# Graph network layer with edge messages, then two graph convolutions

A Trainium2 kernel in raw Bass, and a series of changes to it. Each change is traced through the code, then its result is given.

The kernel builds a table of node rows and then, in `message_pass`, treats the edges in groups of eight tiles of 128. For each group the GpSimd queue gathers table rows into one of four slots of `rows`, the tensor engine forms the edge part in PSUM, and the vector engine joins both and computes a variance. Two steps later the rows are scaled into one of two halves of `hid`, tiles 0 to 3 by the vector engine alone and tiles 4 to 7 by the scalar engine's `multiply` followed by the vector engine's `shift`; the scalar engine then applies GELU. A one-hot matmul sums the messages in a window of 64 nodes, which is loaded, added to and stored back. Explicit semaphores with running counts order the engines; the convolution passes use the same ring of four groups.

## The inputs

The reference program's inputs, by name, type and shape:

~~~text
x: float32 [12500, 128]
src: int32 [412500]
dst: int32 [412500]
edge_attr_32: float32 [412500, 32]
L0_gnn_W1: float32 [160, 256]
L0_gnn_b1: float32 [256]
L0_gnn_g1: float32 [256]
L0_gnn_be1: float32 [256]
L0_gnn_W2: float32 [256, 128]
L0_gnn_b2: float32 [128]
L0_gnn_Wu: float32 [256, 128]
L0_gnn_bu: float32 [128]
L0_gnn_gu: float32 [128]
L0_gnn_beu: float32 [128]
L1_gnn_W0: float32 [128, 128]
L1_gnn_b0: float32 [128]
L1_gnn_g0: float32 [128]
L1_gnn_be0: float32 [128]
L1_gnn_W1: float32 [128, 128]
L1_gnn_b1: float32 [128]
L1_gnn_g1: float32 [128]
L1_gnn_be1: float32 [128]
~~~

## The kernel

This version passes the check below. Parts that the changes do not touch are left out, as marked.

~~~python
import concourse.bass as bass
from concourse import mybir
from contextlib import ExitStack
F32 = mybir.dt.float32
I32 = mybir.dt.int32
ALU = mybir.AluOpType
ACT = mybir.ActivationFunctionType
AX = mybir.AxisListType
P = 128
TG = 8
GE = TG * P
WIN = 64
WIN_SHIFT = 6
RING = 4
CHUNK = 2
NC_CH = TG // CHUNK
DVE_CH = NC_CH // 2
D = 128
ED = 32
H = 256
TV = H + ED
TR = 320
HC = H + 1
QK = P // ED
EPS = 1e-5
NEWTON = 2 + 3 * 3
NB = 7
def wait_for(engine, sem, count):
    if isinstance(count, int) and count <= 0:
        return
    engine.wait_ge(sem, count)
def carry(engine, sem):
    engine.sem_inc(sem, 1)
def ring_steps(engine, n, step):
    for k in range(RING):
        step(k, 0, k)
    with engine.Fori(1, n // RING) as i:
        for k in range(RING):
            step(i * RING + k, i, k)
# ... lines 40 to 60 left out
def semaphores(nc, m, prefix, names):
    for n in names:
        if f"{prefix}_{n}" not in m["sems"]:
            m["sems"][f"{prefix}_{n}"] = nc.alloc_semaphore(name=f"{prefix}_{n}")
    return [m["sems"][f"{prefix}_{n}"] for n in names]
# ... lines 66 to 77 left out
def prepare(nc, sh, a, m):
    with ExitStack() as ctx:
        def sb(name, shape, dt=F32):
            return ctx.enter_context(nc.sbuf_tensor(name, shape, dt))
# ... lines 82 to 98 left out
        turned = ctx.enter_context(nc.psum_tensor("prep_turned", [P, 12, P], F32))
        prods = ctx.enter_context(nc.psum_tensor("prep_prods", [P, 512], F32))
        (loaded_w, loaded_dst, zero_set, cleared, made, centred, turned_ok, copied, prods_ok, folded,
         range_ok, chain, range_out, range_in) = semaphores(nc, m, "prep", [
            "loaded_w", "loaded_dst", "zero_set", "cleared", "made", "centred", "turned", "copied", "prods",
            "folded", "range", "chain", "range_out", "range_in"])
# ... lines 105 to 131 left out
        def _(act):
            act.wait_ge(zero_set, 1)
            acc, *conv_acc = m["acc"]
            for r in range(0, sh.NT, 4):
                k = min(4, sh.NT - r)
                act.dma_start(acc[r * P:(r + k) * P, :].rearrange("(p k) c -> p (k c)", p=P),
                              zeros[:, 0:k * HC]).then_inc(zeroed, 16)
            act.dma_start(acc[sh.NP:sh.ACC, :], zeros[0:WIN, 0:HC]).then_inc(zeroed, 16)
            for other in conv_acc:
                act.dma_start(other[sh.NP:sh.ACC, :], zeros[0:WIN, 0:D]).then_inc(zeroed, 16)
        @block.gpsimd
        def _(pool):
            nc.gpsimd.memset(zeros[:, :], 0.0).then_inc(zero_set, 1)
            nc.gpsimd.memset(m["ident"][:, :], 0.0).then_inc(cleared, 1)
            pool.wait_ge(cleared, 1)
            nc.gpsimd.affine_select(out=m["ident"][:, :], in_=m["ident"][:, :], compare_op=ALU.not_equal, fill=1.0,
                                    base=0, pattern=[[-1, P]], channel_multiplier=1).then_inc(made, 1)
            nc.gpsimd.iota(iota_i[:, :], pattern=[[1, WIN]], base=0, channel_multiplier=0).then_inc(made, 1)
            nc.gpsimd.memset(m["wm"][:, :, :], 0.0).then_inc(made, 1)
            nc.gpsimd.memset(m["expo"][:, :], -0.5).then_inc(made, 1)
        @block.vector
        def _(dve):
            count = [0]
            def link(ins):
                count[0] += 1
                ins.then_inc(chain, 1)
                dve.wait_ge(chain, count[0])
            dve.wait_ge(loaded_dst, 32)
# ... lines 160 to 165 left out
            link(nc.vector.tensor_scalar(shifted[:, :], span[:, :], WIN_SHIFT, None, ALU.logical_shift_right))
            nc.vector.tensor_scalar(need[:, :], shifted[:, :], 1, None, ALU.add).then_inc(range_ok, 1)
            dve.wait_ge(made, 4)
            link(nc.vector.tensor_copy(m["iota"][:, :], iota_i[:, :]))
# ... lines 170 to 173 left out
            for j, (t, o) in enumerate(((w1x, m["w1c"]), (w1e, w1e), (m["b1b"], m["b1b"]))):
                nc.vector.tensor_scalar(o[:, :], t[:, :], mean[:, j:j + 1], None, ALU.add).then_inc(centred, 1)
            dve.wait_ge(turned_ok, 1)
            for r in range(3):
# ... lines 178 to 184 left out
            dve.wait_ge(prods_ok, 1)
            nc.vector.tensor_scalar(m["wtab"][:, H:TV], prods[:, 0:ED], 2.0 / H, None, ALU.mult).then_inc(folded, 1)
            nc.vector.tensor_scalar(m["btab"][:, H:TV], prods[:, ED:2 * ED], 2.0 / H, None, ALU.mult).then_inc(folded, 1)
            for q in range(QK):
                r = slice(q * ED, (q + 1) * ED)
# ... lines 190 to 215 left out
def node_table(nc, sh, a, m):
    with ExitStack() as ctx:
        def sb(name, shape, dt=F32):
            return ctx.enter_context(nc.sbuf_tensor(name, shape, dt))
# ... lines 220 to 222 left out
        ps_row = [ctx.enter_context(nc.psum_tensor(f"tab_ps_row{k}", [P, 512], F32)) for k in range(2)]
        ps_pc = [ctx.enter_context(nc.psum_tensor(f"tab_ps_pc{k}", [P, 512], F32)) for k in range(2)]
        x_in0, x_in1, multiplied, biased, squared, out0, out1, padded = semaphores(nc, m, "tab", [
            "x_in0", "x_in1", "multiplied", "biased", "squared", "row_out0", "row_out1", "padded"])
        x_in, row_out = [x_in0, x_in1], [out0, out1]
        block = ctx.enter_context(nc.Block())
        @block.sync
        def _(sp):
            def step(b, i, h):
                wait_for(sp, multiplied, b * NB - NB)
                carry(sp, m["went"][2])
                sp.dma_start(xt[:, h, :, :], a["xt"][:, bass.ds(b * (NB * P), NB * P)].rearrange(
                    "p (c n) -> p c n", n=P)).then_inc(x_in[h], 16)
            pair_steps(sp, sh.NT // NB, step)
            sp.wait_ge(m["acc_zeroed"], 16 * (-(-sh.NT // 4) + 3))
        @block.gpsimd
        def _(pool):
            nc.gpsimd.memset(row[:, :, :, TV + 1:TR], 0.0).then_inc(padded, 1)
        @block.tensor
        def _(pe):
            def step(c, i, j):
                h, k = j // NB, j % 2
                if j % NB == 0:
                    pe.wait_ge(x_in[h], i * 16 + 16)
                wait_for(pe, biased, c - 1)
                x = xt[:, h, j % NB, :]
                nc.tensor.matmul(ps_row[k][:, 0:TV], x, m["wtab"][:, :], start=True, stop=True)
                nc.tensor.matmul(ps_pc[k][:, 0:H], x, m["w1c"][:, :], start=True, stop=True).then_inc(multiplied, 1)
            tile_steps(pe, sh.NT, step)
        @block.vector
        def _(dve):
            def step(c, i, j):
                h, k = j // NB, j % 2
                dve.wait_ge(multiplied, c + 1)
                if j % NB == 0:
                    wait_for(dve, row_out[h], i * 16)
                wait_for(dve, squared, c - 1)
                nc.vector.tensor_tensor(row[:, h, j % NB, 0:TV], ps_row[k][:, 0:TV], m["btab"][:, :], ALU.add)
                nc.vector.tensor_tensor(pc[:, k, :], ps_pc[k][:, 0:H], m["b1b"][:, :], ALU.add).then_inc(biased, 1)
            tile_steps(dve, sh.NT, step)
# ... lines 263 to 265 left out
            def step(c, i, j):
                h, k = j // NB, j % 2
                act.wait_ge(biased, c + 1)
                nc.scalar.activation(pc[:, k, :], pc[:, k, :], ACT.Square, scale=H ** -0.5,
                                     accum_out=row[:, h, j % NB, TV:TV + 1]).then_inc(squared, 1)
                if j % NB == NB - 1:
                    act.wait_ge(squared, c + 1)
                    act.dma_start(m["table"][bass.ds((c - (NB - 1)) * P, NB * P), :].rearrange(
                        "(c p) r -> p c r", p=P), row[:, h, :, :]).then_inc(row_out[h], 16)
# ... lines 275 to 277 left out
def window_add(nc, ctx, sh, m, name, acc, width, summed, ps_sum):
    held = ctx.enter_context(nc.sbuf_tensor(f"{name}_window", [WIN, width], F32))
    win_in, win_out, added = semaphores(nc, m, "win", ["in", "out", "added"])
    def store(act, s):
        act.wait_ge(added, s + 1)
        carry(act, m["went"][1])
        low = nc.scalar.value_load(m["low"][0:1, bass.ds(s, 1)], min_val=0, max_val=sh.NP)
        act.dma_start(acc[bass.ds(low, WIN), :], held[:, :]).then_inc(win_out, 16)
    def load(act, s):
        wait_for(act, win_out, s * 16)
        carry(act, m["went"][1])
        low = nc.scalar.value_load(m["low"][0:1, bass.ds(s, 1)], min_val=0, max_val=sh.NP)
        act.dma_start(held[:, :], acc[bass.ds(low, WIN), :]).then_inc(win_in, 16)
    def add(dve, s, k):
        dve.wait_ge(summed, s + 1)
        dve.wait_ge(win_in, s * 16 + 16)
        nc.vector.tensor_tensor(held[:, :], held[:, :], ps_sum[k % 2][0:WIN, 0:width], ALU.add).then_inc(added, 1)
# ... lines 295 to 297 left out
def message_pass(nc, sh, a, m):
    with ExitStack() as ctx:
        def sb(name, shape, dt=F32):
            return ctx.enter_context(nc.sbuf_tensor(name, shape, dt))
        idx = sb("msg_idx", [P, RING * TG], I32)
        ea_t = sb("msg_ea_t", [P, RING, CHUNK, P])
        ea_n = sb("msg_ea_n", [P, RING, TG, ED])
        rows = sb("msg_rows", [P, RING, TG, TR])
        prod = sb("msg_prod", [P, TG, ED])
        dot = sb("msg_dot", [P, 2, TG])
        var = sb("msg_var", [P, 2, TG])
        half = sb("msg_half", [P, 2, TG])
        guess = sb("msg_guess", [P, 2, TG], I32)
        shifted = sb("msg_shifted", [P, 2, TG], I32)
        root = sb("msg_root", [P, 2, 2, TG])
        work = sb("msg_work", [P, 2, TG])
        rstd = sb("msg_rstd", [P, 2, TG])
        hid = sb("msg_hid", [P, 2, TG, HC])
        onehot = sb("msg_onehot", [P, 2, TG, WIN])
        ps_e = ctx.enter_context(nc.psum_tensor("msg_ps_e", [P, 2, CHUNK, 512], F32))
        ps_sum = [ctx.enter_context(nc.psum_tensor(f"msg_ps_sum{k}", [P, 512], F32)) for k in range(2)]
        edges_in = semaphores(nc, m, "msg", [f"edges_in{k}" for k in range(RING)])
        gathered = m["gathered"]
        (ea_done, joined, stat, var_ok, newton, multiplied, scaled, activated, placed, summed, ones_set) = own = semaphores(
            nc, m, "msg", ["ea_done", "joined", "stat", "var_ok", "newton", "multiplied", "scaled", "activated", "placed", "summed",
                             "ones_set"])
        store, load, add, stored, added, win_sems = window_add(nc, ctx, sh, m, "msg", m["acc"][0], HC, summed, ps_sum)
        block = ctx.enter_context(nc.Block())
        @block.sync
        def _(sp):
            def step(s, i, k):
                wait_for(sp, var_ok, s - (RING - 1))
                carry(sp, m["went"][2])
                sp.dma_start(idx[:, k * TG:(k + 1) * TG],
                             a["src"][bass.ds(s * P, P), :]).then_inc(edges_in[k], 16)
                sp.dma_start(ea_t[:, k, :, :], a["ea_t"][bass.ds(s * P, P), :].rearrange("p (c e) -> p c e", c=CHUNK)
                             ).then_inc(edges_in[k], 16)
                sp.dma_start(ea_n[:, k, :, :], a["ea_n"][bass.ds(s * P, P), :].rearrange("p (t d) -> p t d", t=TG)
                             ).then_inc(edges_in[k], 16)
            ring_steps(sp, sh.G, step)
        @block.gpsimd
        def _(pool):
            nc.gpsimd.memset(hid[:, :, :, H:HC], 1.0).then_inc(ones_set, 1)
            def step(s, i, k):
                pool.wait_ge(edges_in[k], i * 48 + 48)
                for t in range(TG):
                    if t in (0, TG // 2):
                        wait_for(pool, scaled, s * NC_CH - NC_CH * RING + (t // CHUNK + NC_CH // 2))
                        carry(pool, m["went"][0])
                    nc.gpsimd.indirect_dma_start(
                        rows[:, k, t, :], None, m["table"],
                        bass.IndirectOffsetOnAxis(idx[:, k * TG + t:k * TG + t + 1], axis=0)).then_inc(gathered[k][t], 16)
            ring_steps(pool, sh.G, step)
        @block.tensor
        def _(pe):
            def edge_part(s, i, k):
                pe.wait_ge(edges_in[k], i * 48 + 48)
                for c in range(NC_CH):
                    wait_for(pe, joined, s * NC_CH + (c - 1))
                    for j in range(CHUNK):
                        t = c * CHUNK + j
                        last = nc.tensor.matmul(ps_e[:, c % 2, j, 0:TV], ea_t[:, k, t // QK, :], m["wm"][:, t % QK, :],
                                                start=True, stop=True)
                    last.then_inc(ea_done, 1)
            def segment_sum(s, k):
                pe.wait_ge(placed, s + 1)
                wait_for(pe, added, s - 1)
                for c in range(NC_CH):
                    pe.wait_ge(activated, s * NC_CH + (c + 1))
                    for t in range(c * CHUNK, (c + 1) * CHUNK):
                        last = nc.tensor.matmul(ps_sum[k][0:WIN, 0:HC], onehot[:, k, t, :], hid[:, k, t, :],
                                                start=(t == 0), stop=(t == TG - 1))
                last.then_inc(summed, 1)
            def step(s, i, k):
                edge_part(s, i, k)
                if not isinstance(s, int) or s >= 3:
                    segment_sum(s - 3, (k - 3) % 2)
# ... lines 375 to 379 left out
        def _(dve):
            def join(s, i, k, c):
                for t in range(c * CHUNK, (c + 1) * CHUNK):
                    dve.wait_ge(gathered[k][t], i * 16 + 16)
                dve.wait_ge(ea_done, s * NC_CH + (c + 1))
                r = rows[:, k, c * CHUNK:(c + 1) * CHUNK, 0:TV]
                nc.vector.tensor_tensor(r, r, ps_e[:, c % 2, :, 0:TV], ALU.add).then_inc(joined, 1)
            def var_products(s, i, k):
                dve.wait_ge(edges_in[k], i * 48 + 48)
                dve.wait_ge(joined, s * NC_CH + NC_CH)
                nc.vector.tensor_tensor(prod[:, :, :], rows[:, k, :, H:TV], ea_n[:, k, :, :], ALU.mult).then_inc(stat, 1)
            def var_dot(s):
                dve.wait_ge(stat, s * 3 + 1)
                nc.vector.tensor_reduce(dot[:, 0, :], prod[:, :, :], AX.X, ALU.add).then_inc(stat, 1)
            def var_row(s, k):
                dve.wait_ge(stat, s * 3 + 2)
                nc.vector.tensor_tensor(dot[:, 1, :], dot[:, 0, :], rows[:, k, :, TV], ALU.add).then_inc(stat, 1)
            def var_eps(s, k):
                dve.wait_ge(stat, s * 3 + 3)
                nc.vector.tensor_scalar(var[:, k % 2, :], dot[:, 1, :], EPS, EPS, ALU.add, ALU.max).then_inc(var_ok, 1)
            def root_shift(pair):
                dve.wait_ge(var_ok, pair * 2 + 2)
                nc.vector.tensor_scalar(half[:, :, :], var[:, :, :], -0.5, None, ALU.mult)
                nc.vector.tensor_scalar(shifted[:, :, :], var[:, :, :].bitcast(I32), 1, None,
                                        ALU.logical_shift_right).then_inc(newton, 1)
            def root_guess(pair):
                dve.wait_ge(newton, pair * NEWTON + 1)
                nc.vector.tensor_scalar(guess[:, :, :], shifted[:, :, :], -1.0, float(0x5f3759df), ALU.mult,
                                        ALU.add).then_inc(newton, 1)
            roots = [guess[:, :, :].bitcast(F32), root[:, 0, :, :], root[:, 1, :, :], rstd[:, :, :]]
            def root_square(pair, r):
                dve.wait_ge(newton, pair * NEWTON + (2 + 3 * r))
                nc.vector.tensor_tensor(work[:, :, :], roots[r], roots[r], ALU.mult).then_inc(newton, 1)
            def root_times(pair, r):
                dve.wait_ge(newton, pair * NEWTON + (3 + 3 * r))
                nc.vector.tensor_tensor(work[:, :, :], work[:, :, :], half[:, :, :], ALU.mult).then_inc(newton, 1)
            def root_step(pair, r):
                dve.wait_ge(newton, pair * NEWTON + (4 + 3 * r))
                if r == 2:
                    wait_for(dve, scaled, pair * 2 * NC_CH)
                nc.vector.scalar_tensor_tensor(out=roots[r + 1], in0=work[:, :, :], scalar=1.5, in1=roots[r],
                                               op0=ALU.add, op1=ALU.mult).then_inc(newton, 1)
            def place(s, k):
                wait_for(dve, summed, s - 1)
                nc.vector.tensor_tensor(onehot[:, k % 2, :, :], m["iota"][:, None, :].broadcast_to([P, TG, WIN]),
                                        m["place"][:, bass.ds(s * TG, TG)][:, :, None].broadcast_to([P, TG, WIN]),
                                        ALU.is_equal).then_inc(placed, 1)
            def scale(s, k, pair, t):
                if t == 0:
                    dve.wait_ge(newton, pair * NEWTON + NEWTON)
                    wait_for(dve, summed, s - 1)
                ins = nc.vector.scalar_tensor_tensor(
                    out=hid[:, k % 2, t, 0:H], in0=rows[:, k, t, 0:H], scalar=rstd[:, k % 2, t:t + 1],
                    in1=m["be1b"][:, :], op0=ALU.mult, op1=ALU.add)
                if t % CHUNK == CHUNK - 1:
                    ins.then_inc(scaled, 1)
            def shift(s, k, c):
                dve.wait_ge(multiplied, s * (NC_CH - DVE_CH) + (c - DVE_CH + 1))
                h = hid[:, k % 2, c * CHUNK:(c + 1) * CHUNK, 0:H]
                nc.vector.tensor_tensor(h, h, m["be1b"][:, None, :].broadcast_to([P, CHUNK, H]), ALU.add).then_inc(
                    scaled, 1)
            def even_step(s, i, k):
                pair = i * 2 + k // 2 - 1
                join(s, i, k, 0)
                root_shift(pair)
                join(s, i, k, 1)
                root_guess(pair)
                if not isinstance(s, int):
                    add(dve, s - 4, k)
                root_square(pair, 0)
                place(s - 2, k)
                root_times(pair, 0)
                join(s, i, k, 2)
                root_step(pair, 0)
                join(s, i, k, 3)
                root_square(pair, 1)
                var_products(s, i, k)
                root_times(pair, 1)
                var_dot(s)
                root_step(pair, 1)
                var_row(s, k)
                root_square(pair, 2)
                var_eps(s, k)
                root_times(pair, 2)
                root_step(pair, 2)
                for t in range(DVE_CH * CHUNK):
                    scale(s - 2, (k - 2) % RING, pair, t)
                for c in range(DVE_CH, NC_CH):
                    shift(s - 2, k, c)
            def odd_step(s, i, k):
                pair = i * 2 + k // 2 - 1
                kl = (k - 2) % RING
                join(s, i, k, 0)
                scale(s - 2, kl, pair, 0)
                join(s, i, k, 1)
                scale(s - 2, kl, pair, 1)
                if not isinstance(s, int):
                    add(dve, s - 4, k)
                place(s - 2, k)
                scale(s - 2, kl, pair, 2)
                join(s, i, k, 2)
                scale(s - 2, kl, pair, 3)
                join(s, i, k, 3)
                var_products(s, i, k)
                shift(s - 2, k, 2)
                var_dot(s)
                shift(s - 2, k, 3)
                var_row(s, k)
                var_eps(s, k)
            def step(s, i, k):
                if isinstance(s, int) and s < 2:
                    for c in range(NC_CH):
                        join(s, i, k, c)
                    var_products(s, i, k)
                    var_dot(s)
                    var_row(s, k)
                    var_eps(s, k)
                elif k % 2 == 0:
                    even_step(s, i, k)
                else:
                    odd_step(s, i, k)
            ring_steps(dve, sh.G, step)
            last_pair = sh.G // 2 - 1
            add(dve, sh.G - 4, 0)
            add(dve, sh.G - 3, 1)
            root_shift(last_pair)
            root_guess(last_pair)
            for r in range(3):
                root_square(last_pair, r)
                root_times(last_pair, r)
                root_step(last_pair, r)
            for g in (sh.G - 2, sh.G - 1):
                place(g, g % RING)
                for t in range(DVE_CH * CHUNK):
                    scale(g, g % RING, last_pair, t)
                for c in range(DVE_CH, NC_CH):
                    shift(g, g, c)
            add(dve, sh.G - 2, 2)
            add(dve, sh.G - 1, 3)
        @block.scalar
        def _(act):
            def multiply(s, k, pair):
                act.wait_ge(newton, pair * NEWTON + NEWTON)
                wait_for(act, summed, s - 1)
                for t in range(DVE_CH * CHUNK, TG):
                    ins = nc.scalar.activation(hid[:, k % 2, t, 0:H], rows[:, k, t, 0:H], ACT.Identity,
                                               scale=rstd[:, k % 2, t:t + 1])
                    if t % CHUNK == CHUNK - 1:
                        ins.then_inc(multiplied, 1)
            def gelu(s, k):
                for c in range(NC_CH):
                    act.wait_ge(scaled, s * NC_CH + (c + 1))
                    h = hid[:, k % 2, c * CHUNK:(c + 1) * CHUNK, 0:H]
                    nc.scalar.activation(h, h, ACT.Gelu).then_inc(activated, 1)
            act.wait_ge(ones_set, 1)
            def step(s, i, k):
                pair = i * 2 + k // 2 - 1
                if k % 2 and (not isinstance(s, int) or s >= 2):
                    multiply(s - 2, (k - 2) % RING, pair)
                if not isinstance(s, int):
                    store(act, s - 4)
                if not isinstance(s, int) or s >= 3:
                    load(act, s - 3)
                if k % 2 == 0 and (not isinstance(s, int) or s >= 2):
                    multiply(s - 2, (k - 2) % RING, pair)
                if not isinstance(s, int) or s >= 2:
                    gelu(s - 2, k % 2)
            ring_steps(act, sh.G, step)
            store(act, sh.G - 4)
            load(act, sh.G - 3)
            store(act, sh.G - 3)
            load(act, sh.G - 2)
            for g in (sh.G - 2, sh.G - 1):
                multiply(g, g % RING, sh.G // 2 - 1)
                gelu(g, g % 2)
            store(act, sh.G - 2)
            load(act, sh.G - 1)
            store(act, sh.G - 1)
            stored(act)
    return [*edges_in, *own, *win_sems]
def conv_pass(nc, sh, a, m, layer):
    name = f"conv{layer}"
    with ExitStack() as ctx:
        idx = ctx.enter_context(nc.sbuf_tensor(f"{name}_idx", [P, RING * TG], I32))
        rows = ctx.enter_context(nc.sbuf_tensor(f"{name}_rows", [P, RING, TG, D], F32))
        onehot = ctx.enter_context(nc.sbuf_tensor(f"{name}_onehot", [P, 2, TG, WIN], F32))
        ps_sum = [ctx.enter_context(nc.psum_tensor(f"{name}_ps_sum{k}", [P, 512], F32)) for k in range(2)]
        idx_in = semaphores(nc, m, "conv", [f"idx_in{k}" for k in range(RING)])
        gathered = m["gathered"]
        placed, summed = own = semaphores(nc, m, "conv", ["placed", "summed"])
        store, load, add, stored, added, win_sems = window_add(nc, ctx, sh, m, name, m["acc"][1 + layer], D, summed,
                                                               ps_sum)
        block = ctx.enter_context(nc.Block())
        @block.sync
        def _(sp):
            def step(s, i, k):
                for t in range(TG):
                    wait_for(sp, gathered[k][t], i * 16)
                carry(sp, m["went"][2])
                sp.dma_start(idx[:, k * TG:(k + 1) * TG], a["src"][bass.ds(s * P, P), :]).then_inc(idx_in[k], 16)
            ring_steps(sp, sh.G, step)
        @block.gpsimd
        def _(pool):
            def step(s, i, k):
                pool.wait_ge(idx_in[k], i * 16 + 16)
                wait_for(pool, summed, s - (RING - 1))
                carry(pool, m["went"][0])
                for t in range(TG):
                    nc.gpsimd.indirect_dma_start(
                        rows[:, k, t, :], None, m["conv_table"][layer],
                        bass.IndirectOffsetOnAxis(idx[:, k * TG + t:k * TG + t + 1], axis=0)).then_inc(gathered[k][t], 16)
            ring_steps(pool, sh.G, step)
        @block.tensor
        def _(pe):
            def step(s, i, k):
                pe.wait_ge(placed, s + 1)
                wait_for(pe, added, s - 1)
                for t in range(TG):
                    pe.wait_ge(gathered[k][t], i * 16 + 16)
                    last = nc.tensor.matmul(ps_sum[k % 2][0:WIN, 0:D], onehot[:, k % 2, t, :], rows[:, k, t, :],
                                            start=(t == 0), stop=(t == TG - 1))
                last.then_inc(summed, 1)
            ring_steps(pe, sh.G, step)
        @block.vector
        def _(dve):
            def step(s, i, k):
                if not isinstance(s, int) or s >= 2:
                    add(dve, s - 2, k)
                wait_for(dve, summed, s - 1)
                nc.vector.tensor_tensor(onehot[:, k % 2, :, :], m["iota"][:, None, :].broadcast_to([P, TG, WIN]),
                                        m["place"][:, bass.ds(s * TG, TG)][:, :, None].broadcast_to([P, TG, WIN]),
                                        ALU.is_equal).then_inc(placed, 1)
            ring_steps(dve, sh.G, step)
            add(dve, sh.G - 2, 2)
            add(dve, sh.G - 1, 3)
        @block.scalar
        def _(act):
            def step(s, i, k):
                if not isinstance(s, int) or s >= 2:
                    store(act, s - 2)
                if not isinstance(s, int) or s >= 1:
                    load(act, s - 1)
# ... lines 622 to 627 left out
def rounds_of(nc, sh, m, one_round):
    reset, moved = semaphores(nc, m, "rounds", ["reset", "moved"])
    with nc.Block() as block:
        @block.vector
        def _(dve):
            nc.vector.tensor_copy(m["place"][:, :], m["place_first"][:, :, :].rearrange("p g t -> p (g t)")).then_inc(
                reset, 1)
            nc.vector.tensor_copy(m["low"][:, :], m["low_first"][:, :]).then_inc(reset, 1)
            dve.wait_ge(reset, 2)
    rounds = nc.values_load(m["rounds"][0:1, 0:1], min_val=1, max_val=sh.NP // WIN + 1,
                            skip_runtime_bounds_check_because="a group's dst lie in the nodes, so the spans do")
    with nc.Fori(0, rounds):
        used = one_round()
        with nc.Block() as block:
            @block.vector
            def _(dve):
                nc.vector.tensor_scalar(m["place"][:, :], m["place"][:, :], -float(WIN), None, ALU.add).then_inc(
                    moved, 1)
                nc.vector.tensor_scalar(m["low"][:, :], m["low"][:, :], WIN, sh.NP, ALU.add, ALU.min).then_inc(
                    moved, 1)
                dve.wait_ge(moved, 2)
# ... lines 649 to 677 left out
def node_update(nc, sh, a, m):
    NT = sh.NT
# ... lines 680 to 682 left out
    with ExitStack() as c2:
        def sb2(name, shape, dt=F32):
            return c2.enter_context(nc.sbuf_tensor(name, shape, dt))
# ... lines 686 to 689 left out
        ps_t = c2.enter_context(nc.psum_tensor("upd_ps_t", [P, 8, 2 * P], F32))
        ps_u = c2.enter_context(nc.psum_tensor("upd_ps_u", [P, 2, 8, D], F32))
        in0, in1, turned, copied, multiplied, based, made_u, stats_ok = semaphores(nc, m, "upd", [
            "in0", "in1", "turned", "copied", "multiplied", "based", "made_u", "stats"])
        loaded = [in0, in1]
        block = c2.enter_context(nc.Block())
        @block.sync
        def _(sp):
            def step(b, i, h):
                wait_for(sp, made_u, b - 1)
                carry(sp, m["went"][2])
                sp.dma_start(sums[:, h, :, :], m["acc"][0][bass.ds(b * (NB * P), NB * P), :].rearrange(
                    "(c p) r -> p c r", p=P)).then_inc(loaded[h], 16)
                sp.dma_start(xt[:, h, :, :], a["xt"][:, bass.ds(b * (NB * P), NB * P)].rearrange(
                    "p (c n) -> p c n", n=P)).then_inc(loaded[h], 16)
            pair_steps(sp, n_b, step)
            sp.dma_start(m["x2"][:, :, :], a["x_rows"]).then_inc(m["loaded_x"], 16)
        @block.vector
        def _(dve):
# ... lines 709 to 717 left out
            def collect(b, h):
                dve.wait_ge(multiplied, b * 2 + 2)
                dve.wait_ge(based, b + 1)
                nc.vector.tensor_tensor(u[:, bass.ds(b * NB, NB), :], ps_u[:, h, 0:NB, :], bias[:, :, :],
# ... lines 722 to 728 left out
            def step(b, i, h):
                base(b, i, h)
                if not isinstance(b, int) or b >= 1:
                    spread(b - 1)
                collect(b, h)
# ... lines 734 to 737 left out
        def _(pe):
            def turn(b, i, h, part):
# ... lines 740 to 745 left out
                last.then_inc(turned, 1)
            def multiply(b, h, part):
                pe.wait_ge(copied, b * 2 + (part + 1))
                if part == 0:
                    wait_for(pe, made_u, b - 1)
                for c in parts[part]:
                    nc.tensor.matmul(ps_u[:, h, c, :], xt[:, h, c, :], m["wu"][:, 0, :], start=True, stop=False)
                    for r in range(2):
                        last = nc.tensor.matmul(ps_u[:, h, c, :], s_cols[:, c, r, :], m["w2u"][:, r, :],
                                                start=False, stop=(r == 1))
                last.then_inc(multiplied, 1)
            def step(b, i, h):
                turn(b, i, h, 0)
                if not isinstance(b, int) or b >= 1:
                    multiply(b - 1, 1 - h, 1)
                turn(b, i, h, 1)
                multiply(b, h, 0)
# ... lines 763 to 765 left out
        def _(act):
            def step(b, i, h):
                for part, tiles in enumerate(parts):
                    act.wait_ge(turned, b * 2 + (part + 1))
                    wait_for(act, multiplied, b * 2 + (part - 1))
                    r = slice(tiles[0], tiles[-1] + 1)
                    nc.scalar.activation(s_cols[:, r, :, :].rearrange("p c r d -> p (c r d)"), flat(ps_t[:, r, :]),
                                         ACT.Copy).then_inc(copied, 1)
            pair_steps(act, n_b, step)
    chain, ready, normed, shifted, gelu_ok = semaphores(nc, m, "ln", [
        "chain", "ready", "normed", "shifted", "gelu"])
    with nc.Block() as block:
        @block.scalar
        def _(act):
            def normalise(b):
# ... lines 781 to 783 left out
                last.then_inc(normed, 1)
            def gelu(b):
                act.wait_ge(shifted, b + 1)
                t = u[:, b * NB:(b + 1) * NB, :]
                nc.scalar.activation(t, t, ACT.Gelu).then_inc(gelu_ok, 1)
# ... lines 789 to 795 left out
        def _(dve):
            count = [0]
            def link(ins):
                count[0] += 1
                ins.then_inc(chain, 1)
                dve.wait_ge(chain, count[0])
            mean_rstd(nc, dve, link, st, mv, rs[:, :], tmp).then_inc(ready, 1)
# ... lines 803 to 829 left out
def conv_table(nc, sh, a, m, layer):
    name = f"ctab{layer}"
    n_b = sh.NT // NB
    with ExitStack() as ctx:
        def sb(n, shape, dt=F32):
            return ctx.enter_context(nc.sbuf_tensor(f"{name}_{n}", shape, dt))
# ... lines 836 to 838 left out
        ps_t = ctx.enter_context(nc.psum_tensor(f"{name}_ps_t", [P, 2, 8, D], F32))
        ps_h = ctx.enter_context(nc.psum_tensor(f"{name}_ps_h", [P, 2, 8, D], F32))
        scaled_x, normed, kept, turned, columns, multiplied, scaled, out0, out1 = own = semaphores(nc, m, "ctab", [
            "scaled_x", "normed", "kept", "turned", "columns", "multiplied", "scaled", "out0", "out1"])
        row_out = [out0, out1]
        block = ctx.enter_context(nc.Block())
        @block.scalar
        def _(act):
            def step(b, i, h):
                wait_for(act, multiplied, b - 1)
                if layer == 0:
                    act.wait_ge(normed, b + 1)
                    nc.scalar.activation(m["x2"][:, bass.ds(b * NB, NB), :], xr[:, h, :, :], ACT.Copy).then_inc(kept, 1)
                    act.wait_ge(turned, b + 1)
                    nc.scalar.activation(flat(hs[:, h, :, :]), flat(ps_t[:, h, 0:NB, :]), ACT.Copy).then_inc(columns, 1)
                else:
                    nc.scalar.activation(flat(hs[:, h, :, :]), m["cols"][:, bass.ds(b * (NB * P), NB * P)], ACT.Relu,
                                         bias=m["shift"][:, 0:1], scale=m["gain"][:, 0:1]).then_inc(columns, 1)
            pair_steps(act, n_b, step)
        @block.tensor
        def _(pe):
            def turn(b, h):
# ... lines 861 to 864 left out
                last.then_inc(turned, 1)
            def multiply(b, h):
                pe.wait_ge(columns, b + 1)
                wait_for(pe, scaled, b - 1)
                for c in range(NB):
                    last = nc.tensor.matmul(ps_h[:, h, c, :], hs[:, h, c, :], m["wc"][:, layer, :], start=True,
                                            stop=True)
                last.then_inc(multiplied, 1)
            def step(b, i, h):
                if layer == 0:
                    turn(b, h)
                    if not isinstance(b, int) or b >= 1:
                        multiply(b - 1, 1 - h)
                else:
                    multiply(b, h)
# ... lines 880 to 884 left out
        def _(dve):
# ... lines 886 to 895 left out
            def times_dinv(b, i, h):
                dve.wait_ge(row_out[h], i * 32 + 32)
                dve.wait_ge(multiplied, b + 1)
                nc.vector.tensor_tensor(out[:, h, :, :], ps_h[:, h, 0:NB, :], across(batch_of(m["dinv"], b)),
                                        ALU.mult).then_inc(scaled, 1)
            def step(b, i, h):
                if layer == 0:
                    normalise(b, h)
                    if not isinstance(b, int) or b >= 2:
                        times_dinv(b - 2, i - 1, h)
                else:
                    times_dinv(b, i, h)
# ... lines 908 to 913 left out
            def step(b, i, h):
                sp.wait_ge(scaled, b + 1)
                carry(sp, m["went"][2])
                for target in (m["conv_table"][layer], m["acc"][1 + layer]):
                    sp.dma_start(target[bass.ds(b * (NB * P), NB * P), :].rearrange("(c p) d -> p c d", p=P),
                                 out[:, h, :, :]).then_inc(row_out[h], 16)
# ... lines 920 to 925 left out
def batch_norm(nc, sh, a, m, layer):
    name = f"bn{layer}"
    n_b = sh.NT // NB
    with ExitStack() as ctx:
        def sb(n, shape, dt=F32):
            return ctx.enter_context(nc.sbuf_tensor(f"{name}_{n}", shape, dt))
# ... lines 932 to 937 left out
        ps_c = ctx.enter_context(nc.psum_tensor(f"{name}_ps_c", [P, 2, 8, P], F32))
# ... lines 939 to 943 left out
        def _(sp):
            def step(b, i, h):
                wait_for(sp, turned, b - 1)
                carry(sp, m["went"][2])
                sp.dma_start(sums[:, h, :, :], m["acc"][1 + layer][bass.ds(b * (NB * P), NB * P), :].rearrange(
                    "(c p) d -> p c d", p=P)).then_inc(loaded[h], 16)
            pair_steps(sp, n_b, step)
        @block.tensor
        def _(pe):
            def step(b, i, h):
                pe.wait_ge(scaled, b + 1)
                wait_for(pe, filled, b - 1)
                for c in range(NB):
                    last = nc.tensor.transpose(ps_c[:, h, c, :], sums[:, h, c, :], m["ident"][:, :])
                last.then_inc(turned, 1)
            pair_steps(pe, n_b, step)
        @block.scalar
        def _(act):
            def step(b, i, h):
                act.wait_ge(turned, b + 1)
                nc.scalar.activation(m["cols"][:, bass.ds(b * (NB * P), NB * P)], flat(ps_c[:, h, 0:NB, :]),
                                     ACT.Identity, bias=m["colc"][:, layer, 0:1]).then_inc(filled, 1)
            act.wait_ge(m["loaded_conv"], 16 * 8)
            pair_steps(act, n_b, step)
        @block.vector
        def _(dve):
            def step(b, i, h):
                dve.wait_ge(loaded[h], i * 16 + 16)
                nc.vector.tensor_tensor(sums[:, h, :, :], sums[:, h, :, :], across(m["dinv"][:, bass.ds(b * NB, NB)]),
                                        ALU.mult).then_inc(scaled, 1)
# ... lines 974 to 990 left out
def last_norm(nc, sh, a, m, out):
    NT = sh.NT
    full = sh.N // P
    rest = sh.N - full * P
    with ExitStack() as ctx:
        def sb(n, shape, dt=F32):
            return ctx.enter_context(nc.sbuf_tensor(f"fin_{n}", shape, dt))
# ... lines 998 to 1002 left out
        ps_y = ctx.enter_context(nc.psum_tensor("fin_ps_y", [P, 2, 8, P], F32))
# ... lines 1004 to 1011 left out
            def step(b, i, h):
                wait_for(act, turned, b - 1)
                nc.scalar.activation(flat(hs[:, h, :, :]), m["cols"][:, bass.ds(b * (NB * P), NB * P)], ACT.Relu,
                                     bias=m["shift"][:, 0:1], scale=m["gain"][:, 0:1]).then_inc(clipped, 1)
# ... lines 1016 to 1023 left out
        def _(pe):
            def step(b, i, h):
                pe.wait_ge(clipped, b + 1)
                wait_for(pe, joined, b - 1)
                for c in range(NB):
                    last = nc.tensor.transpose(ps_y[:, h, c, :], hs[:, h, c, :], m["ident"][:, :])
                last.then_inc(turned, 1)
            pair_steps(pe, n_b, step)
        @block.vector
        def _(dve):
            def join(b, h):
                dve.wait_ge(turned, b + 1)
                xb = flat(m["x2"][:, bass.ds(b * NB, NB), :])
                nc.vector.scalar_tensor_tensor(out=xb, in0=xb, scalar=2.0, in1=flat(ps_y[:, h, 0:NB, :]),
                                               op0=ALU.mult, op1=ALU.add).then_inc(joined, 1)
# ... lines 1039 to 1044 left out
            def step(b, i, h):
                join(b, h)
                spread(b)
# ... lines 1048 to 1080 left out
def build(nc, a, out, n_nodes, n_groups):
    sh = Shape(n_nodes, n_groups)
    NT = sh.NT
    with ExitStack() as ctx:
        def sb(name, shape, dt=F32):
            return ctx.enter_context(nc.sbuf_tensor(name, shape, dt))
        def dram(name, shape, dt=F32):
            return nc.dram_tensor(name, shape, dt, kind="Internal").ap()
# ... lines 1089 to 1114 left out
        with ExitStack() as uctx:
            for n, shape in (("u", [P, NT, D]), ("u_st", [P, NT, 6]), ("u_mv", [P, 2, NT]), ("u_rs", [P, NT]),
                             ("u_tmp", [P, 3, NT])):
                m[n] = uctx.enter_context(nc.sbuf_tensor(n, shape, F32))
# ... lines 1119 to 1147 left out
_WEIGHTS = ["L0_gnn_W1", "L0_gnn_b1", "L0_gnn_g1", "L0_gnn_be1", "L0_gnn_W2", "L0_gnn_b2", "L0_gnn_Wu", "L0_gnn_bu",
            "L0_gnn_gu", "L0_gnn_beu", "L1_gnn_W0", "L1_gnn_b0", "L1_gnn_g0", "L1_gnn_be0", "L1_gnn_W1", "L1_gnn_b1",
            "L1_gnn_g1", "L1_gnn_be1"]
def kernel(x, src, dst, edge_attr_32, **weights):
# ... lines 1152 to 1158 left out
    t = {n: nc.dram_tensor(n, v.shape, mybir.dt.from_np(v.dtype), kind="ExternalInput").ap()
# ... lines 1160 to 1164 left out
    out = nc.dram_tensor("out", [x.shape[0], D], F32, kind="ExternalOutput").ap()
# ... lines 1166 to 1169 left out
~~~

## The check

Each version is built for the chip and then run in the instruction-level simulator with its race detector on. The run must end, and the outputs must be finite and agree with the reference within bounds. A version can fail by a data race (a PSUM bank conflict among them), a semaphore race, a deadlock, NaN or inf, wrong values, a read of memory that it has not written, or a refusal by the build. The simulator fills memory that was never written with NaN and refuses most reads of bytes that still belong to an earlier tile.

## Change 1, to the kernel above

~~~diff
--- before.py
+++ after.py
@@ -340,10 +340,9 @@
             nc.gpsimd.memset(hid[:, :, :, H:HC], 1.0).then_inc(ones_set, 1)
             def step(s, i, k):
                 pool.wait_ge(edges_in[k], i * 48 + 48)
+                wait_for(pool, scaled, s * NC_CH - NC_CH * (RING - 1))
+                carry(pool, m["went"][0])
                 for t in range(TG):
-                    if t in (0, TG // 2):
-                        wait_for(pool, scaled, s * NC_CH - NC_CH * RING + (t // CHUNK + NC_CH // 2))
-                        carry(pool, m["went"][0])
                     nc.gpsimd.indirect_dma_start(
                         rows[:, k, t, :], None, m["table"],
                         bass.IndirectOffsetOnAxis(idx[:, k * TG + t:k * TG + t + 1], axis=0)).then_inc(gathered[k][t], 16)
~~~

The gather loop in `message_pass` now waits on `scaled` and calls `carry` once per group, before the first gather, instead of once before each half of the tiles. Two things are to be checked: whether the `scaled` count awaited covers every read of slot `k` of `rows` by the group that last held it, and whether the vector engine reaches that count without needing the gathers held behind it.

Group `s - 4` last held slot `k`. Its tiles 0 to 3 are read by `scale`, which gives two increments of `scaled`. Tiles 4 to 7 are read by `multiply`; `shift` waits on `multiplied` before it gives the other two. The odd tile's increment covers the even tile, since the Trainium skill's PSUM page calls the vector and scalar queues strict FIFO. `scale` also waits on `newton`, which follows `var_ok` and so the reads in `var_products` and `var_row`. Four increments per group make 4(s - 4) + 4 = 4s - 12, and `s * NC_CH - NC_CH * (RING - 1)` is 4s - 12: zero for group 3, 4 for group 4. Every reader is covered.

The vector engine scales group s - 4 in its step s - 2, where it joins group s - 2. The Pool queue, held in step s, has issued all gathers through group s - 1. `multiply` of group s - 4 needs sums only through group s - 6, made in tensor step s - 3. No part of this needs group s, so the count is reached. `carry` still follows the wait.

Verdict: it passes the check.

Result: the version passed the check.

## Change 2, to the kernel above

~~~diff
--- before.py
+++ after.py
@@ -462,10 +462,8 @@
                 var_eps(s, k)
                 root_times(pair, 2)
                 root_step(pair, 2)
-                for t in range(DVE_CH * CHUNK):
+                for t in range(TG):
                     scale(s - 2, (k - 2) % RING, pair, t)
-                for c in range(DVE_CH, NC_CH):
-                    shift(s - 2, k, c)
             def odd_step(s, i, k):
                 pair = i * 2 + k // 2 - 1
                 kl = (k - 2) % RING
@@ -480,11 +478,13 @@
                 join(s, i, k, 2)
                 scale(s - 2, kl, pair, 3)
                 join(s, i, k, 3)
+                scale(s - 2, kl, pair, 4)
                 var_products(s, i, k)
-                shift(s - 2, k, 2)
+                scale(s - 2, kl, pair, 5)
                 var_dot(s)
-                shift(s - 2, k, 3)
+                scale(s - 2, kl, pair, 6)
                 var_row(s, k)
+                scale(s - 2, kl, pair, 7)
                 var_eps(s, k)
             def step(s, i, k):
                 if isinstance(s, int) and s < 2:
~~~

In `even_step` and `odd_step` the vector engine now calls `scale` for all eight tiles, in place of four `scale` calls and two `shift` calls. Two things are to be checked: whether all writes to tiles 4 to 7 of `hid`, from either engine, are ordered and leave the intended value for `gelu`, and whether the `scaled` counts awaited before `rows` and `rstd` are overwritten cover all their readers.

In the steps, the vector engine now writes tiles 4 to 7 of `hid` as `rows` times `rstd` plus `be1b`. The scalar engine's `step` still calls `multiply`, whose loop `for t in range(DVE_CH * CHUNK, TG)` writes the same tiles as `rows` times `rstd` alone. Take group 0. `multiply` waits for `newton` to reach `pair * NEWTON + NEWTON`, 11 for pair 0; its `summed` count is -1 and is skipped. The eleventh increment comes from `root_step(pair, 2)`, before the first `scale`. `scale` has waits only under `if t == 0:`, and none names `multiplied`; the wait on it went with `shift`. So both engines write tile 4 of half 0 in either order, a data race on `hid`. If the scalar write lands last, `be1b` is lost.

`scaled` now rises at t = 5 and 7 without `multiplied`. Its counts no longer cover the scalar engine's reads of `rows` before a gather, or of `rstd` before `root_step`. That second fault needs group 4 or pair 1, so the clash in group 0 is met first.

Verdict: it fails with a data race.

Result: the version failed with a data race.

~~~text
RaceCondition: Single-core race (core 0)
WRITE(msg_hid) without proper synchronization with prior op WRITE(msg_hid) which is DVE instruction #271, but this WRITE is only synchronized with DVE instructions through #266.
Prior Instruction I-1507 : DVE TensorScalarPtr out=[dt.float32@msg_hid_set+1028:[[4112, 128], [1, 256]]] in=[dt.float32@msg_rows_set+1280:[[10240, 128], [1, 256]], dt.float32@msg_rstd_set+4:[[16, 128], [1, 1]], dt.float32@be1b_set:[[256, 128], [1, 256]]] op0=AluOpType.mult reverse0=False op1=AluOpType.add reverse1=False apply_transpose=False is_tensor_scalar_addr=False is_scalar_tensor_tensor=True is_tensor_tensor_scan=False negate_second_output=False 
[cut]
~~~

## Change 3, to the kernel above

~~~diff
--- before.py
+++ after.py
@@ -510,10 +510,8 @@
                 root_step(last_pair, r)
             for g in (sh.G - 2, sh.G - 1):
                 place(g, g % RING)
-                for t in range(DVE_CH * CHUNK):
+                for t in range(TG):
                     scale(g, g % RING, last_pair, t)
-                for c in range(DVE_CH, NC_CH):
-                    shift(g, g, c)
             add(dve, sh.G - 2, 2)
             add(dve, sh.G - 1, 3)
         @block.scalar
~~~

For the last two groups, after `ring_steps`, the vector engine now calls `scale` on all eight tiles and no longer calls `shift`. Two things are to be checked: whether each `scaled` count that `gelu` awaits for these groups means its chunk of `hid` holds the final value, and whether all writes to tiles 4 to 7 of `hid` by the vector and scalar engines are ordered by a semaphore.

For groups `sh.G - 2` and `sh.G - 1`, `scale` raises `scaled` at t = 1, 3, 5 and 7, so `gelu` still finds four increments per group and no wait is starved. But the scalar engine still runs `multiply(g, g % RING, sh.G // 2 - 1)` before `gelu(g, g % 2)`, and that writes tiles 4 to 7 as `rows` times `rstd` without `be1b`. The increments at t = 5 and 7 follow the vector engine's writes alone. They do not say which engine wrote the chunk last, so the value is not settled.

For group `sh.G - 2`, `multiply` waits for `newton` at `pair * NEWTON + NEWTON` and for `summed` at `sh.G - 3`. `root_step(last_pair, 2)` supplies that `newton` count, ahead of `place` and every `scale` of the group. `scale` has waits only under `if t == 0:`, on `newton` and `summed`; the wait on `multiplied` stood in `shift`. From there the two engines reach tile 4 of the same half of `hid` independently. No semaphore orders the two writes, which is a data race; a later scalar write drops `be1b`.

Verdict: it fails with a data race.

Result: the version failed with a data race.

~~~text
RaceCondition: Single-core race (core 0)
WRITE(msg_hid) without proper synchronization with prior op WRITE(msg_hid) which is DVE instruction #9107, but this WRITE is only synchronized with DVE instructions through #9101.
Prior Instruction I-2023 : DVE TensorScalarPtr out=[dt.float32@msg_hid_set+1028:[[4112, 128], [1, 256]]] in=[dt.float32@msg_rows_set+6400:[[10240, 128], [1, 256]], dt.float32@msg_rstd_set+4:[[16, 128], [1, 1]], dt.float32@be1b_set:[[256, 128], [1, 256]]] op0=AluOpType.mult reverse0=False op1=AluOpType.add reverse1=False apply_transpose=False is_tensor_scalar_addr=False is_scalar_tensor_tensor=True is_tensor_tensor_scan=False negate_second_output=False 
[cut]
~~~
